# Graph network: one convolution layer and two relational attention layers

A Trainium2 kernel in raw Bass, and a series of changes to it. Each change is traced through the code, then its result is given.

PE sorts the edges by one-hot matmuls into ten buckets of 128 destination nodes, each made of pairs of two 128-edge tiles whose limits are in `bnd`. In every layer Pool gathers source rows from DRAM into the slots of `ring`, SP relays each arrival into `g_in`, DVE builds weighted one-hots in `zw`, and PE accumulates their product with the rows in PSUM. `w_in` tells PE that a one-hot is written and `w_used` tells DVE and Pool that a tile's matmuls are over. In layers 1 and 2 `spread` copies per-node values to edges, and the weights in `al` come from scores, maxima and an exponential. DVE and ACT finish each bucket with bias, normalisation and residual, and SP stores `xs` to `out`.

## The inputs

The reference program's inputs, by name, type and shape:

~~~text
x: float32 [1250, 768]
src: int32 [20000]
dst: int32 [20000]
edge_type_3: int32 [20000]
L0_gnn_W: float32 [768, 768]
L0_gnn_b: float32 [768]
L1_gnn_W1: float32 [3, 768, 768]
L1_gnn_q1: float32 [768, 4]
L1_gnn_k1: float32 [768, 4]
L1_gnn_b1: float32 [768]
L1_gnn_W2: float32 [3, 768, 768]
L1_gnn_q2: float32 [768, 1]
L1_gnn_k2: float32 [768, 1]
L1_gnn_b2: float32 [768]
~~~

## The kernel

This version passes the check below. Parts that the changes do not touch are left out, as marked.

~~~python
from contextlib import ExitStack
import concourse.bass as bass
from concourse import mybir
ALU = mybir.AluOpType
ACT = mybir.ActivationFunctionType
AX = mybir.AxisListType
F32 = mybir.dt.float32
BF16 = mybir.dt.bfloat16
F16 = mybir.dt.float16
I32 = mybir.dt.int32
ds = bass.ds
P = 128
N = 1250
E = 20000
D = 768
R = 3
NT = (N + P - 1) // P
NP_ = NT * P
KT = D // P
LAST = N - (NT - 1) * P
EP, EC = 125, 160
assert EP * EC == E
PAIR = 2 * P
MAXPAIRS = (E + NT * (PAIR - 1)) // PAIR
PAIRS_STEP = 3
NPAIR = R * NT * PAIRS_STEP
KB = 2 * PAIRS_STEP
SPREAD = 4
SPREAD_BANK = 2
MAX_AT = (1, 3, 5, 7, 8, 9)
MAX_STEPS = (R - 1) * len(MAX_AT)
SQ, SM = 32, 8
assert MAX_STEPS >= NT and len(MAX_AT) % 2 == 0
assert NPAIR >= MAXPAIRS + 2
T = 2 * NPAIR
HALF = D // 2
RING = 4
ROW = D + 4
GROUPS_W = {3: 2, 7: 2, 11: 1, 14: 1}
GROUPS_P = (2, 2, 2, 2, 1, 1, 1, 1, 1, 1)
ROUND = 12582912.0
NEG = -1.5e38
EPS_LN = 1e-5
EPS_Z = 1e-16
SLOPE = 0.2
def gnn_kernel(nc, x, src, dst, edge_type, W0, b0, W1, q1, k1, b1, W2, q2, k2, b2, out, debug=None):
    HEADS = {1: 4, 2: 1}
    Wd = {1: W1, 2: W2}
    qd = {1: q1, 2: q2}
    kd = {1: k1, 2: k2}
    bd = {0: b0, 1: b1, 2: b2}
    WIDTH = {0: D + 1, 1: D + HEADS[1], 2: D + HEADS[2]}
    rows = {l: nc.dram_tensor(f"rows{l}", [NP_ if l == 0 else R * NP_, WIDTH[l]], F32).ap() for l in (0, 1, 2)}
    keys = {l: nc.dram_tensor(f"keys{l}", [R * NP_, HEADS[l]], F32).ap() for l in (1, 2)}
    with ExitStack() as ctx:
        def sb(name, shape, dt=F32):
            return ctx.enter_context(nc.sbuf_tensor(name, shape, dt))
        def sem(name):
            return ctx.enter_context(nc.semaphore(name))
        ps = ctx.enter_context(nc.psum_tensor("ps", [P, 8, 512], F32))
# ... lines 61 to 78 left out
        at = [0]
        def temp(words, dt=F32, parts=P):
            v = stf[0:parts, at[0]:at[0] + words]
            at[0] += words
            assert at[0] <= T * P // 2
            return v if dt == F32 else v.bitcast(dt)
# ... lines 85 to 101 left out
        PB = 8
# ... lines 103 to 117 left out
        al = sb("al", [P, T * 4])
        fields = al[:, 0:2 * T].rearrange("p (f c) -> p f c", f=2)
        t_r = al[:, 2 * T:3 * T]
        t_s = al[:, 3 * T:4 * T]
        tl = sb("tl", [P, T])
        idx0 = sb("idx0", [P, T], I32)
        idxr = sb("idxr", [P, T + KB], I32)
        idxs = sb("idxs", [P, 2 * RING], I32)
        kidx = sb("kidx", [P, 2, 2 * PAIRS_STEP], I32)
        rmask = sb("rmask", [P, T, R], BF16)
        tot = sb("tot", [P, NT])
        cnt = sb("cnt", [P, NT])
        pstart = sb("pstart", [P, 2, NT + 6])
        base = sb("base", [P, NT])
        bounds = sb("bounds", [P, NT + 1], I32)
        deg = sb("deg", [P, NT])
        dinv = sb("dinv", [P, NT])
        dinv2 = sb("dinv2", [P, NT])
        stats = sb("stats", [P, 2, 6])
# ... lines 137 to 191 left out
        x1_ready = sem("x1_ready")
        s_w = {l: sem(f"s_w{l}") for l in (1, 2)}
        s_wb = {l: [sem(f"s_wb{l}_{i}") for i in range(2)] for l in (1, 2)}
        stage_in = {l: sem(f"stage_in{l}") for l in (1, 2)}
        stage_out = {l: [sem(f"stage_out{l}_{i}") for i in range(2)] for l in (1, 2)}
        qv_done = sem("qv_done")
        kst_ready, s_keys = sem("kst_ready"), sem("s_keys")
        q16_ready = sem("q16_ready")
        st_tail = sem("st_tail")
        oh_in = sem("oh_in")
        spread_read = sem("spread_read")
        qe_done = {l: sem(f"qe_done{l}") for l in (1, 2)}
        qs_ready = sem("qs_ready")
        k_in = {l: [sem(f"k_in{l}_{i}") for i in range(2)] for l in (1, 2)}
        k_used = {l: sem(f"k_used{l}") for l in (1, 2)}
        k_ix = sem("k_ix")
        al_step = {l: sem(f"al_step{l}") for l in (1, 2)}
        nm_step = {l: sem(f"nm_step{l}") for l in (1, 2)}
        b_used = {l: sem(f"b_used{l}") for l in (1, 2)}
# ... lines 211 to 223 left out
        NW = R * KT
        tbank = [2 * (n % 2) for n in range(NW + NT)] + [4 + 2 * (n % 2) for n in range(2 * NT)]
        def tbuf(n):
            return psf[:, tbank[n] * 512:tbank[n] * 512 + D]
        def load_bounds(eng):
            eng.wait_ge(bounds_ready, 1)
            return [0] + [eng.value_load(bounds[0:1, j:j + 1], min_val=j, max_val=MAXPAIRS) for j in range(1, NT + 1)]
# ... lines 231 to 233 left out
        def _(sp):
# ... lines 235 to 239 left out
            sp.wait_ge(xpad, 1)
            sp.dma_start(xs[0:LAST, NT - 1, :], x[(NT - 1) * P:N, :]).then_inc(s_x[3], 16)
            for a, v in enumerate((qd[1], kd[1])):
                with nc.allow_non_contiguous_dma(reason="small vectors"):
                    sp.dma_start(qk1[:, :, a, :], v.rearrange("(t p) h -> p t h", p=P)).then_inc(s_qk, 16)
            def prepare_load(l, r, buf):
                sp.dma_start(wreg[:, buf, :, :], Wd[l][r].rearrange("(k p) n -> p k n", p=P)).then_inc(wprep_in[buf], 16)
            prepare_load(1, 0, 0)
            prepare_load(1, 1, 1)
            for a, v in enumerate((qd[2], kd[2])):
                sp.dma_start(qkb[:, a, :], v.rearrange("d o -> (d o)").partition_broadcast(P)).then_inc(s_qkb, 16)
            sp.dma_start(bias[:, :], bd[0].partition_broadcast(P)).then_inc(s_bias[0], 16)
            sp.wait_ge(wt_used, KT)
            prepare_load(1, 2, 0)
# ... lines 254 to 259 left out
            for nt in range(NT):
                sp.wait_ge(hw_ready, 2 * nt + 2)
                sp.dma_start(rows[0][nt * P:(nt + 1) * P, 0:D], hw0[:, nt, :]).then_inc(s_rows0, 16)
            sp.wait_ge(dinv_ready, 1)
            with nc.allow_non_contiguous_dma(reason="one column"):
                sp.dma_start(rows[0].rearrange("(t p) d -> p t d", p=P)[:, :, D:D + 1], dinv[:, :].unsqueeze(2)).then_inc(s_rows0, 16)
            bnd = load_bounds(sp)
            groups = (bnd[NT] + (RING - 1)) // RING
            def relay(l):
                sp.sem_inc(g_in[l], 1)
                with sp.Fori(0, groups) as g:
                    for s in range(2 * RING):
                        sp.wait_ge(g_sem[l][s], 16 * (g + 1))
                        sp.sem_inc(g_in[l], 1)
            relay(0)
            def load_weights(l, r):
                sp.dma_start(wreg[:, r % 2, :, :], Wd[l][r].rearrange("(k p) n -> p k n", p=P)).then_inc(s_wb[l][r % 2], 16)
            sp.wait_ge(x1_ready, NT)
            sp.dma_start(bias[:, :], bd[1].partition_broadcast(P)).then_inc(s_bias[1], 16)
            for l in (1, 2):
                if l == 1:
# ... lines 281 to 305 left out
                if l == 1:
                    sp.wait_ge(hn_ready, 3 * NT)
                    sp.dma_start(bias[:, :], bd[2].partition_broadcast(P)).then_inc(s_bias[2], 16)
            for j in range(NT):
                n = P if j < NT - 1 else LAST
                sp.wait_ge(o_ready, j + 1)
                sp.dma_start(out[j * P:j * P + n, :], xs[0:n, j, :]).then_inc(s_out, 16)
            sp.wait_ge(s_out, 16 * NT)
            if debug:
# ... lines 315 to 319 left out
        def _(pool):
            nc.gpsimd.iota(iota_f[:, :], [[1, T]], base=0, channel_multiplier=0, allow_small_or_imprecise_dtypes=True).then_inc(pool_c, 1)
            nc.gpsimd.iota(iota_h[:, :], [[1, T]], base=0, channel_multiplier=0, allow_small_or_imprecise_dtypes=True).then_inc(pool_c, 1)
            nc.gpsimd.iota(iota_p[:, :], [[0, 1]], base=0, channel_multiplier=1, allow_small_or_imprecise_dtypes=True).then_inc(pool_c, 1)
            nc.gpsimd.memset(half[:, :], -0.5).then_inc(pool_c, 1)
            nc.gpsimd.memset(zero16[:, :], 0.0).then_inc(pool_c, 1)
            nc.gpsimd.memset(ones[:, :], 1.0).then_inc(pool_c, 1)
            nc.gpsimd.memset(idxr[:, T:T + KB], 0).then_inc(pool_c, 1)
# ... lines 328 to 332 left out
            with pool.Fori(0, EC // PB) as g:
                pool.wait_ge(tg_in, g * PB + 1)
                nc.gpsimd.tensor_copy(dcol[:, :], dloc[:, ds(g * PB, PB)]).then_inc(dcol_in, 1)
                pool.wait_ge(dcol_in, g + 1)
                pool.sem_inc(turn, 1)
                for b in range(PB):
                    pool.wait_ge(perm_free, g * PB + (b + 1))
                    pool.sem_inc(turn, 1)
                    nc.gpsimd.tensor_scalar(oh_tg[:, b, :], iota_h[0:EP, 0:P], dcol[:, b:b + 1], None, ALU.is_equal).then_inc(tg_in, 1)
            pool.wait_ge(deg_ready, 1)
            nc.gpsimd.tensor_tensor(dinv[:, :], deg[:, :], half[:, :], ALU.pow).then_inc(dinv_ready, 1)
            bnd = load_bounds(pool)
            groups = (bnd[NT] + (RING - 1)) // RING
            def gather_rows(l, idx, ix0):
                with pool.Fori(0, groups) as g:
                    pool.wait_ge(g_in[l], 2 * RING * g + 1)
                    nc.gpsimd.tensor_copy(idxs[:, :], idx[:, ds(g * (2 * RING), 2 * RING)]).then_inc(ix, 1)
                    pool.wait_ge(ix, g + (ix0 + 1))
                    pool.sem_inc(turn, 1)
                    for s in range(2 * RING):
                        if s % 2 == 0:
                            pool.wait_ge(w_used[l], g * (2 * RING) + (s + 2))
                            pool.sem_inc(turn, 1)
                        nc.gpsimd.indirect_dma_start(ring[:, s, 0:WIDTH[l]], None, rows[l], bass.IndirectOffsetOnAxis(idxs[:, s:s + 1], 0)).then_inc(g_sem[l][s], 16)
# ... lines 357 to 363 left out
            for l in (1, 2):
                H = HEADS[l]
                batches2 = (bnd[NT] + (2 * PAIRS_STEP - 1)) // (2 * PAIRS_STEP)
                def ask_keys(hf, batch, n):
                    nc.gpsimd.tensor_copy(kidx[:, hf, :], idxr[:, ds(batch * KB, KB)]).then_inc(k_ix, 1)
                    pool.wait_ge(k_ix, n)
                    pool.sem_inc(turn, 1)
                    for s in range(KB):
                        nc.gpsimd.indirect_dma_start(kb[:, hf, s, 0:H], None, keys[l], bass.IndirectOffsetOnAxis(kidx[:, hf, s:s + 1], 0)).then_inc(k_in[l][hf], 16)
                def score(hf, g):
                    batch = 2 * g + hf
                    pool.wait_ge(k_in[l][hf], 16 * KB * g + 16 * KB)
                    nc.gpsimd.tensor_tensor(atmp[:, 0:KB * H].rearrange("p (c h) -> p c h", h=H), qs[:, ds(batch * (KB * H), KB * H)].rearrange("p (c h) -> p c h", h=H), kb[:, hf, :, 0:H], ALU.add).then_inc(k_used[l], 1)
                    pool.wait_ge(k_used[l], batch + 1)
                    pool.sem_inc(turn, 1)
                    nc.gpsimd.tensor_scalar(btmp[:, 0:KB * H], atmp[:, 0:KB * H], 0.0, SLOPE, ALU.min, ALU.mult).then_inc(b_used[l], 1)
                    nc.gpsimd.tensor_scalar(ctmp[:, 0:KB * H], atmp[:, 0:KB * H], 0.0, None, ALU.max).then_inc(b_used[l], 1)
                    pool.wait_ge(b_used[l], 2 * batch + 2)
                    nc.gpsimd.tensor_tensor(al[:, ds(batch * (KB * H), KB * H)], btmp[:, 0:KB * H], ctmp[:, 0:KB * H], ALU.add).then_inc(al_step[l], PAIRS_STEP)
                    pool.wait_ge(al_step[l], PAIRS_STEP * batch + PAIRS_STEP)
                pool.wait_ge(s_keys, 16 * R * l)
# ... lines 385 to 400 left out
        def _(act):
            def copy_t(n, out_ap, func=ACT.Copy):
                act.wait_ge(t_ready, n + 1)
                return nc.scalar.activation(out_ap, tbuf(n), func)
# ... lines 405 to 410 left out
            for nt in range(NT):
                n = NW + nt
                copy_t(n, hT[:, :, nt * P:(nt + 1) * P], ACT.Relu).then_inc(t_free, 1)
                if nt >= 1:
                    for h in range(2):
                        act.wait_ge(p_ready, 2 * (nt - 1) + h + 1)
                        nc.scalar.activation(hw0[:, nt - 1, h * HALF:(h + 1) * HALF], ps[:, 4 + h, 0:HALF], ACT.Copy).then_inc(hw_ready, 1)
            for h in range(2):
                act.wait_ge(p_ready, 2 * (NT - 1) + h + 1)
                nc.scalar.activation(hw0[:, NT - 1, h * HALF:(h + 1) * HALF], ps[:, 4 + h, 0:HALF], ACT.Copy).then_inc(hw_ready, 1)
            bnd = load_bounds(act)
            act.wait_ge(perm_in, EC)
            for k in range(2 * (SPREAD - 1)):
                nc.scalar.activation(stT[:, ds(bnd[NT] * PAIR + k * P, P)], zero16[:, 0:P], ACT.Copy).then_inc(st_tail, 1)
            with act.Fori(0, bnd[NT]) as i:
                act.wait_ge(st_ready, i + 2)
                nc.scalar.activation(stT[:, ds(i * PAIR, PAIR)], ps[:, ds(i % 2 + 6, 1), 0:P].bitcast(BF16), ACT.Copy).then_inc(st_copied, 1)
            for l in (1, 2):
                H = HEADS[l]
# ... lines 430 to 446 left out
                act.wait_ge(al_ready, l)
                nc.scalar.activation(al[:, 0:T * H], me[:, 0:T * H], ACT.Exp).then_inc(e_ready, 1)
                if l == 1:
                    W = HALF // 2 + 1
                    for j in range(NT):
# ... lines 452 to 459 left out
                        if j >= 1:
                            act.wait_ge(hn_ready, 2 * NT + j)
                        nc.scalar.activation(etmp[:, :], hn[:, j % 2, :], ACT.Relu, scale=-1.0).then_inc(elu_neg, 1)
                        act.wait_ge(elu_neg, j + 1)
                        nc.scalar.activation(etmp[:, :], etmp[:, :], ACT.Exp, scale=-1.0).then_inc(elu_exp, 1)
                        if j >= 2:
                            copy_t(NW + 2 * NT + j - 2, hT[:, :, (j - 2) * P:(j - 1) * P]).then_inc(t_free, 1)
# ... lines 467 to 469 left out
        def _(dve):
            chain = [0]
            def link(ins):
                chain[0] += 1
                ins.then_inc(dve_c, 1)
                dve.wait_ge(dve_c, chain[0])
            V = nc.vector
            V.memset(xs[96:P, NT - 1, :], 0.0).then_inc(xpad, 1)
            dve.wait_ge(pool_c, 7)
            V.tensor_scalar(ident[:, :], iota_f[:, 0:P], iota_p[:, 0:1], None, ALU.is_equal).then_inc(consts, 1)
            V.tensor_scalar(ident16[:, :], iota_f[:, 0:P], iota_p[:, 0:1], None, ALU.is_equal).then_inc(consts, 1)
            V.tensor_scalar(upper[:, :], iota_f[0:EP, 0:P], iota_p[0:EP, 0:1], None, ALU.is_gt).then_inc(consts, 1)
            dve.wait_ge(s_edges, 48)
            link(V.tensor_copy(e_f, e_i))
# ... lines 484 to 522 left out
            def moments(j):
                V.bn_stats(stats[:, 0, :], xs[:, j, 0:HALF])
                link(V.bn_stats(stats[:, 1, :], xs[:, j, HALF:D]))
                link(V.bn_aggr(mv[:, j, :], stats[:, :, :].rearrange("p a c -> p (a c)")))
# ... lines 527 to 533 left out
            dve.wait_ge(rstd_ready, 1)
            def edge_groups(first, count):
                with dve.Fori(first, first + count) as g:
                    for b in range(PB):
                        c = ds(g * PB + b, 1)
                        dve.wait_ge(perm_free, g * PB + (b + 1))
                        V.tensor_scalar(oh_lo[:, b, :], iota_h[0:EP, 0:P], slot_lo[:, c], None, ALU.is_equal)
                        V.tensor_scalar(oh_hi[:, b, 0, :], iota_h[0:EP, :], slot_hi[:, c], field1[:, c], ALU.is_equal, ALU.mult)
                        V.tensor_scalar(oh_hi[:, b, 1, :], iota_h[0:EP, :], slot_hi[:, c], field2[:, c], ALU.is_equal, ALU.mult).then_inc(perm_in, 1)
            def prepare(r):
                dve.wait_ge(wprep_in[1], 16 * (2 + r))
                if r == 0:
                    dve.wait_ge(s_qkb, 32)
                for k in range(KT):
                    for a in range(2):
                        n = (r * KT + k) * 2 + a
                        if n >= 2:
                            dve.wait_ge(ttr, n - 1)
                        V.tensor_tensor_reduce(stage[:, a, 0:D], wreg[:, 1, k, :], qkb[:, a, :], 1.0, 0.0, ALU.mult, ALU.add, wqk[2][:, k, a, r:r + 1]).then_inc(ttr, 1)
                dve.wait_ge(ttr, 2 * KT * (r + 1))
                dve.sem_inc(wq2_done, 1)
            sorted_ = sum(GROUPS_W.values())
            edge_groups(0, sorted_)
            for j in range(NT):
                if j >= 2:
                    dve.wait_ge(t_ready, NW + j - 1)
                V.tensor_scalar(hn[:, j % 2, :], xs[:, j, :], mv[:, j, 0:1], rstd[:, j:j + 1], ALU.subtract, ALU.mult).then_inc(hn_ready, 1)
                edge_groups(sorted_, GROUPS_P[j])
                sorted_ += GROUPS_P[j]
                if j < R:
                    prepare(j)
            V.memset(stage[:, :, :], 1.0)
            dve.wait_ge(perm_free, EC + PB)
            V.tensor_scalar(deg[:, :], ps[:, 7, 0:NT], 1.0, None, ALU.add).then_inc(deg_ready, 1)
            link(V.tensor_copy(fields[:, :, :], ps[:, 6, 0:2 * T].rearrange("p (f c) -> p f c", f=2)))
            link(V.tensor_scalar(t_s[:, :], fields[:, 0, :], -1.0, 0.0, ALU.add, ALU.max))
            V.tensor_copy(idx0[:, :], t_s[:, :])
            link(V.tensor_scalar(t_r[:, :], fields[:, 1, :], 1.0 / P, -(P / 2 + 0.5) / P, ALU.mult, ALU.add))
            link(V.tensor_scalar(t_r[:, :], t_r[:, :], ROUND, None, ALU.add))
            link(V.tensor_scalar(t_r[:, :], t_r[:, :], -ROUND, 0.0, ALU.add, ALU.max))
            link(V.scalar_tensor_tensor(tl[:, :], t_r[:, :], -float(P), fields[:, 1, :], ALU.mult, ALU.add))
            link(V.tensor_scalar(tl[:, :], tl[:, :], -1.0, None, ALU.add))
            for r in range(R):
                V.tensor_scalar(rmask[:, :, r], t_r[:, :], float(r), None, ALU.is_equal)
            link(V.scalar_tensor_tensor(t_s[:, :], t_r[:, :], float(NP_), t_s[:, :], ALU.mult, ALU.add))
            V.tensor_copy(idxr[:, 0:T], t_s[:, :]).then_inc(slots_ready, 1)
            dve.wait_ge(slots_ready, 1)
            bnd = load_bounds(dve)
            groups = (bnd[NT] + (RING - 1)) // RING
            batches2 = (bnd[NT] + (2 * PAIRS_STEP - 1)) // (2 * PAIRS_STEP)
            dve.wait_ge(dinv_ready, 1)
            dve.wait_ge(s_bias[0], 16)
            dve.wait_ge(hw_ready, 2 * NT)
            link(V.tensor_tensor(dinv2[:, :], dinv[:, :], dinv[:, :], ALU.mult))
            for j in range(NT):
                last = V.scalar_tensor_tensor(xs[:, j, :], hw0[:, j, :], dinv2[:, j:j + 1], xs[:, j, :], ALU.mult, ALU.add)
            link(last)
            for j in range(NT):
                last = V.tensor_tensor(xs[:, j, :], xs[:, j, :], bias[:, :], ALU.add)
            link(last)
            def finish0(j):
                dve.wait_ge(w_used[0], 2 * bnd[j + 1] + 2 * RING)
                x2 = xs[:, j, :].rearrange("p (a c) -> p a c", a=2)
                bk = 2 * (j % 2)
                link(V.scalar_tensor_tensor(x2, ps[:, bk:bk + 2, 0:HALF], dinv[:, j:j + 1], x2, ALU.mult, ALU.add))
                dve.sem_inc(acc_free[0], 1)
                dve.sem_inc(x1_ready, 1)
                moments(j)
            for j in range(NT):
                with dve.Fori(bnd[j], bnd[j + 1]) as i:
                    for b in range(2):
                        t = 2 * i + b
                        if b == 0:
                            dve.wait_ge(st_ready, i + 1)
                        V.tensor_scalar(s16[:, b, :], iota_h[:, 0:P], tl[:, ds(t, 1)], None, ALU.is_equal).then_inc(o16_in, 1)
                        dve.wait_ge(g_in[0], t + 2)
                        dve.wait_ge(w_used[0], t + (2 * RING - 1))
                        V.tensor_scalar(zw[:, 0, b, 0, :], iota_f[:, 0:P], tl[:, ds(t, 1)], ring[:, ds((i % RING) * 2 + b, 1), D:D + 1].rearrange("p a c -> p (a c)"), ALU.is_equal, ALU.mult).then_inc(w_in[0], 1)
                if j >= 1:
                    finish0(j - 1)
            finish0(NT - 1)
            V.tensor_scalar(vare[:, :], mv[:, :, 1], EPS_LN, None, ALU.add).then_inc(var_ready, 1)
            def spread_banks(width, stride):
                per = 512 // stride
                for a in range(-(-NPAIR // per)):
                    n = min(per, NPAIR - a * per)
                    c = (SPREAD_BANK + a) * 512
                    v = psf[:, c:c + n * stride].rearrange("p (i x) -> p i x", x=stride)[:, :, 0:2 * width]
                    yield 2 * a * per, 2 * n, v
            for l in (1, 2):
                H = HEADS[l]
                if l == 1:
                    dve.wait_ge(rstd_ready, 2)
                    for j in range(NT):
                        dve.wait_ge(t_ready, NW + NT + j - 1)
                        V.tensor_scalar(hn[:, j % 2, :], xs[:, j, :], mv[:, j, 0:1], rstd[:, j:j + 1], ALU.subtract, ALU.mult).then_inc(hn_ready, 1)
                if l == 2:
                    dve.wait_ge(s_keys, 16 * R)
# ... lines 632 to 641 left out
                dve.sem_inc(q16_ready, 1)
                dve.wait_ge(g_in[l - 1], 2 * RING * groups + 1)
                dve.wait_ge(qe_done[l], 1)
                for t0, n, v in spread_banks(R * H, SQ):
                    for b in range(2):
                        last = V.tensor_tensor(qe[:, 0:T * R * H].rearrange("p (i b r h) -> p b i r h", b=2, r=R, h=H)[:, b, t0 // 2:(t0 + n) // 2],
                                               v.rearrange("p i (b r h) -> p b i r h", b=2, r=R)[:, b],
                                               rmask[:, :, :].rearrange("p (i b) r -> p b i r", b=2)[:, b, t0 // 2:(t0 + n) // 2].unsqueeze(3).to_broadcast([P, n // 2, R, H]), ALU.mult)
                link(last)
                dve.sem_inc(spread_read, 1)
                V.tensor_reduce(qs[:, 0:T * H].rearrange("p (t h) -> p t h", h=H), qe[:, 0:T * R * H].rearrange("p (t r h) -> p t h r", r=R, h=H), AX.X, ALU.add).then_inc(rows_go[l], 1)
                dve.wait_ge(rows_go[l], 1)
                dve.sem_inc(qs_ready, 1)
                if l == 2:
                    dve.wait_ge(s_bias[2], 16)
                    for j in range(NT):
                        last = V.tensor_tensor(xs[:, j, :], xs[:, j, :], bias[:, :], ALU.add)
                    link(last)
                def maxima(j):
                    bk = 4 + 2 * (j % 2)
                    dve.wait_ge(z_done[l], j + 1)
                    V.tensor_reduce(mx[:, j, 0:H], psf[:, bk * 512:bk * 512 + 2 * H * P].rearrange("p (b h e) -> p h b e", b=2, h=H), AX.XY, ALU.max).then_inc(z_read[l], 1)
                def mask(i, b):
                    V.tensor_scalar(negm[:, ds(i % 2, 1), b, :].rearrange("p a c -> p (a c)"), iota_f[:, 0:P], tl[:, ds(2 * i + b, 1)], NEG, ALU.not_equal, ALU.mult).then_inc(nm_step[l], 1)
                dve.sem_inc(m_chain[l], 1)
                for b in range(2):
                    V.tensor_scalar(negm[:, 0, b, :], iota_f[:, 0:P], tl[:, b:b + 1], NEG, ALU.not_equal, ALU.mult).then_inc(nm_step[l], 1)
                for j in range(NT):
                    run = zw[:, j % 2, :, 0:H, :]
# ... lines 671 to 700 left out
                dve.sem_inc(spread_read, 1)
                V.tensor_scalar(me[:, 0:T * H], me[:, 0:T * H], 0.0, None, ALU.min).then_inc(al_ready, 1)
                dve.wait_ge(e_ready, l)
                def sums(j):
                    dve.wait_ge(w_used[l], 2 * bnd[j + 1] + 2 * RING)
                    bk = 2 * (j % 2)
                    W = HALF // 2 + 1
                    if l == 1:
                        zs = ps[:, bk:bk + 2, 0:2 * W].rearrange("p a (b c) -> p a b c", b=2)[:, :, :, W - 1]
                        link(V.tensor_scalar(z[:, 0:4].rearrange("p (a b) -> p a b", a=2), zs, EPS_Z, None, ALU.add))
                    else:
                        link(V.tensor_scalar(z[:, 0:1], ps[:, bk + 1, HALF:HALF + 1], EPS_Z, None, ALU.add))
                    link(V.reciprocal(rz[:, 0:H], z[:, 0:H]))
                def add_bias(j):
                    if j == 0:
                        dve.wait_ge(s_bias[1], 16)
                    dve.wait_ge(divided, j + 1)
                    V.tensor_tensor(hn[:, j % 2, :], hn[:, j % 2, :], bias[:, :], ALU.add).then_inc(elu_in, 1)
                    dve.wait_ge(elu_in, j + 1)
                def elu(j):
                    dve.wait_ge(elu_exp, j + 1)
                    V.scalar_tensor_tensor(hn[:, j % 2, :], etmp[:, :], -1.0, hn[:, j % 2, :], ALU.add, ALU.max).then_inc(hn_ready, 1)
                def residual(j):
                    x2 = xs[:, j, :].rearrange("p (a c) -> p a c", a=2)
                    bk = 2 * (j % 2)
                    V.scalar_tensor_tensor(x2, ps[:, bk:bk + 2, 0:HALF], rz[:, 0:1], x2, ALU.mult, ALU.add).then_inc(o_ready, 1)
                    dve.wait_ge(o_ready, j + 1)
                    dve.sem_inc(acc_free[l], 1)
                dve.sem_inc(w_in[l], 1)
                for j in range(NT + 1):
                    if j < NT:
                        with dve.Fori(bnd[j], bnd[j + 1]) as i:
                            if H > 1:
                                dve.wait_ge(w_in[l], 2 * i + 1)
                                for b in range(2):
                                    V.tensor_scalar(zw[:, 1, b, 0, :], iota_f[:, 0:P], tl[:, ds(2 * i + b, 1)], None, ALU.is_equal).then_inc(oh_in, 1)
                            for b in range(2):
                                t = 2 * i + b
                                dve.wait_ge(w_used[l], t + (2 * RING - 1))
                                if H > 1:
                                    dve.wait_ge(oh_in, t + 1)
                                    last = V.tensor_tensor(zw[:, 0, b, :, :], zw[:, 1, b, 0:1, :].to_broadcast([P, H, P]), al[:, ds(t * H, H)].unsqueeze(2).to_broadcast([P, H, P]), ALU.mult)
                                else:
                                    last = V.tensor_scalar(zw[:, 0, b, 0, :], iota_f[:, 0:P], tl[:, ds(t, 1)], al[:, ds(t, 1)], ALU.is_equal, ALU.mult)
                                last.then_inc(w_in[l], 1)
                    if j >= 1:
                        sums(j - 1)
                        if l == 1:
                            dve.sem_inc(rz_ready, 1)
                            if j >= 2:
                                elu(j - 2)
                            add_bias(j - 1)
                        else:
# ... lines 754 to 757 left out
        def _(pe):
            mm = nc.tensor.matmul
            def transposes(n, tile):
                for k in range(KT):
                    last = nc.tensor.transpose(tbuf(n)[:, k * P:(k + 1) * P], tile(k), ident[:, :])
                last.then_inc(t_ready, 1)
            pe.wait_ge(consts, 3)
            pe.wait_ge(s_qk, 32)
            def wq_tile(n):
                r, k = n // KT, n % KT
                H = HEADS[1]
                pe.wait_ge(t_free, n + 1)
                o = ps[:, 4, 0:KT * 2 * R * H].rearrange("p (k a r h) -> p k a r h", k=KT, a=2, r=R)[:, k, :, r, :]
                for f in range(KT):
                    last = mm(o, wt[n % 2][:, f * P:(f + 1) * P], qk1[:, f, :, :], start=(f == 0), stop=(f == KT - 1))
                last.then_inc(wt_used, 1)
            def sort_group(g):
                c = PB * g
                if g == 0:
                    pe.wait_ge(perm_in, 1)
                    mm(ps[:, 6, 0:2 * T], zero16[0:EP, 0:P], zero16[0:EP, 0:2 * T], start=True, stop=False, skip_group_check=True)
                    mm(ps[:, 7, 0:NT], zero16[0:EP, 0:P], zero16[0:EP, 0:NT], start=True, stop=False, skip_group_check=True)
                for b in range(PB):
                    pe.wait_ge(perm_in, c + b + 1)
                    mm(ps[:, 6, 0:2 * T], oh_lo[:, b, :], oh_hi[:, b, :, :].rearrange("p f c -> p (f c)"), start=False, stop=False, skip_group_check=True)
                    pe.wait_ge(tg_in, c + b + 2)
                    mm(ps[:, 7, 0:NT], oh_tg[:, b, :], bucket[:, :, c + b], start=False, stop=False, skip_group_check=True).then_inc(perm_free, 1)
            sorted_ = 0
            for n in range(NW):
# ... lines 787 to 794 left out
                if n == 1:
                    pe.wait_ge(ranks_in, 1)
                    mm(ps[:, 7, 0:NT], upper[:, :], rowtot, start=True, stop=True)
                    mm(ps[:, 7, NT:2 * NT], ones[:, :], rowtot, start=True, stop=True).then_inc(ranks_out, 1)
                    pe.sem_inc(perm_free, PB)
                for g in range(GROUPS_W.get(n, 0)):
# ... lines 801 to 805 left out
            for nt in range(NT):
# ... lines 807 to 816 left out
                for h in range(2):
                    if nt >= 1:
                        pe.wait_ge(hw_ready, 2 * (nt - 1) + h + 1)
                    for k in range(KT):
                        last = mm(ps[:, 4 + h, 0:HALF], hT[:, k, nt * P:(nt + 1) * P], w0s[:, k, h * HALF:(h + 1) * HALF], start=(k == 0), stop=(k == KT - 1))
# ... lines 822 to 824 left out
            def open_acc(l, j):
                if j >= 2:
                    pe.wait_ge(acc_free[l], j - 1)
                for a in range(2):
                    mm(ps[:, 2 * (j % 2) + a, 0:HALF + 2], zero16[:, 0:P], zero16[:, 0:HALF + 2], start=True, stop=False, skip_group_check=True)
            def spread(parts, width, stride, done):
                first = SPREAD_BANK * 512
                for a in range(-(-NPAIR * stride // 512)):
                    mm(psf[:, first + a * 512:first + (a + 1) * 512], zero16[:, 0:P], zero16[:, 0:512], start=True, stop=True)
                for j in range(NT):
                    with pe.Fori(bnd[j], bnd[j + 1], SPREAD) as i:
                        for k in range(2 * SPREAD):
                            for part in range(3):
                                last = mm(psf[:, ds(i * stride + (first + k // 2 * stride + k % 2 * width), width)], stT[:, ds(i * PAIR + k * P, P)], parts[:, j, part, 0:width], start=(part == 0), stop=(part == 2))
                last.then_inc(done, 1)
            pe.sem_inc(w_used[0], 2 * RING)
            pe.sem_inc(st_copied, 2)
            pe.sem_inc(st_ready, 1)
            for j in range(NT):
                open_acc(0, j)
                with pe.Fori(bnd[j], bnd[j + 1]) as i:
                    pe.wait_ge(o16_in, 2 * i + 2)
                    pe.wait_ge(st_copied, i + 1)
                    for b in range(2):
                        last = nc.tensor.transpose(ps[:, ds(i % 2 + 6, 1), 0:P].bitcast(BF16).rearrange("p o c -> p (o c)")[:, b * P:(b + 1) * P], s16[:, b, :], ident16[:, :])
                    last.then_inc(st_ready, 1)
                    for b in range(2):
                        pe.wait_ge(w_in[0], 2 * i + (b + 1))
                        for a in range(2):
                            last = mm(ps[:, 2 * (j % 2) + a, 0:HALF], zw[:, 0, b, 0, :], ring[:, ds((i % RING) * 2 + b, 1), a * HALF:(a + 1) * HALF].rearrange("p o c -> p (o c)"), start=False, stop=False, skip_group_check=True)
                        last.then_inc(w_used[0], 1)
            for l in (1, 2):
                H = HEADS[l]
# ... lines 858 to 878 left out
                def project(r, nt):
                    for h in range(2):
                        pe.wait_ge(stage_in[l], r * (2 * NT) + (2 * nt + h + 1))
                        for k in range(KT):
                            o = ds(r % 2, 1)
                            last = mm(ps[:, 2 * (nt % 2) + h, 0:HALF], hT[:, k, nt * P:(nt + 1) * P], wreg[:, o, k, h * HALF:(h + 1) * HALF].rearrange("p o c -> p (o c)"), start=(k == 0), stop=(k == KT - 1))
                        last.then_inc(p_ready, 1)
# ... lines 886 to 903 left out
                pe.wait_ge(stage_in[l], 4 + 2 * R * NT)
                spread(m16, H, SM, me_done[l])
                pe.wait_ge(spread_read, 2 * l)
                pe.sem_inc(w_used[l], 2 * RING)
                for j in range(NT + 1):
                    if j < NT:
                        open_acc(l, j)
                        with pe.Fori(bnd[j], bnd[j + 1]) as i:
                            for b in range(2):
                                pe.wait_ge(w_in[l], 2 * i + (b + 2))
                                pe.wait_ge(g_in[l], 2 * i + (b + 2))
                                row = ring[:, ds((i % RING) * 2 + b, 1), :].rearrange("p o c -> p (o c)")
                                W = HALF // 2 + 1
                                if H == 4:
                                    for h in range(H):
                                        last = mm(ps[:, 2 * (j % 2) + h // 2, (h % 2) * W:(h % 2 + 1) * W], zw[:, 0, b, h, :], row[:, h * W:(h + 1) * W], start=False, stop=False, skip_group_check=True)
                                else:
                                    mm(ps[:, 2 * (j % 2), 0:HALF], zw[:, 0, b, 0, :], row[:, 0:HALF], start=False, stop=False, skip_group_check=True)
                                    last = mm(ps[:, 2 * (j % 2) + 1, 0:HALF + 1], zw[:, 0, b, 0, :], row[:, HALF:D + 1], start=False, stop=False, skip_group_check=True)
                                last.then_inc(w_used[l], 1)
                    if l == 1 and j >= 3:
                        for nt in ([j - 3] if j < NT else [j - 3, j - 2, j - 1]):
                            n = NW + 2 * NT + nt
                            pe.wait_ge(hn_ready, 2 * NT + nt + 1)
                            pe.wait_ge(t_free, n - 1)
                            for k in range(KT):
                                last = nc.tensor.transpose(tbuf(n)[:, k * P:(k + 1) * P], hn[:, nt % 2, k * P:(k + 1) * P], ident[:, :])
                            last.then_inc(t_ready, 1)
_INS = ['x', 'src', 'dst', 'edge_type_3', 'L0_gnn_W', 'L0_gnn_b', 'L1_gnn_W1', 'L1_gnn_q1', 'L1_gnn_k1', 'L1_gnn_b1',
        'L1_gnn_W2', 'L1_gnn_q2', 'L1_gnn_k2', 'L1_gnn_b2']
def kernel(**inputs):
# ... lines 935 to 940 left out
    for name in _INS:
        a = _np.ascontiguousarray(inputs[name])
        arrays[f"in_{name}"] = a
        args.append(nc.dram_tensor(f"in_{name}", a.shape, _mybir.dt.from_np(a.dtype), kind="ExternalInput").ap())
    out = nc.dram_tensor("out_x", (N, D), F32, kind="ExternalOutput").ap()
# ... lines 946 to 949 left out
~~~

## The check

Each version is built for the chip and then run in the instruction-level simulator with its race detector on. The run must end, and the outputs must be finite and agree with the reference within bounds. A version can fail by a data race (a PSUM bank conflict among them), a semaphore race, a deadlock, NaN or inf, wrong values, a read of memory that it has not written, or a refusal by the build. The simulator fills memory that was never written with NaN and refuses most reads of bytes that still belong to an earlier tile.

## Change 1, to the kernel above

~~~diff
--- before.py
+++ after.py
@@ -198,7 +198,6 @@
         kst_ready, s_keys = sem("kst_ready"), sem("s_keys")
         q16_ready = sem("q16_ready")
         st_tail = sem("st_tail")
-        oh_in = sem("oh_in")
         spread_read = sem("spread_read")
         qe_done = {l: sem(f"qe_done{l}") for l in (1, 2)}
         qs_ready = sem("qs_ready")
@@ -726,22 +725,14 @@
                     V.scalar_tensor_tensor(x2, ps[:, bk:bk + 2, 0:HALF], rz[:, 0:1], x2, ALU.mult, ALU.add).then_inc(o_ready, 1)
                     dve.wait_ge(o_ready, j + 1)
                     dve.sem_inc(acc_free[l], 1)
-                dve.sem_inc(w_in[l], 1)
                 for j in range(NT + 1):
                     if j < NT:
                         with dve.Fori(bnd[j], bnd[j + 1]) as i:
-                            if H > 1:
-                                dve.wait_ge(w_in[l], 2 * i + 1)
-                                for b in range(2):
-                                    V.tensor_scalar(zw[:, 1, b, 0, :], iota_f[:, 0:P], tl[:, ds(2 * i + b, 1)], None, ALU.is_equal).then_inc(oh_in, 1)
                             for b in range(2):
                                 t = 2 * i + b
                                 dve.wait_ge(w_used[l], t + (2 * RING - 1))
-                                if H > 1:
-                                    dve.wait_ge(oh_in, t + 1)
-                                    last = V.tensor_tensor(zw[:, 0, b, :, :], zw[:, 1, b, 0:1, :].to_broadcast([P, H, P]), al[:, ds(t * H, H)].unsqueeze(2).to_broadcast([P, H, P]), ALU.mult)
-                                else:
-                                    last = V.tensor_scalar(zw[:, 0, b, 0, :], iota_f[:, 0:P], tl[:, ds(t, 1)], al[:, ds(t, 1)], ALU.is_equal, ALU.mult)
+                                for h in range(H):
+                                    last = V.tensor_scalar(zw[:, 0, b, h, :], iota_f[:, 0:P], tl[:, ds(t, 1)], al[:, ds(t * H + h, 1)], ALU.is_equal, ALU.mult)
                                 last.then_inc(w_in[l], 1)
                     if j >= 1:
                         sums(j - 1)
@@ -910,7 +901,7 @@
                         open_acc(l, j)
                         with pe.Fori(bnd[j], bnd[j + 1]) as i:
                             for b in range(2):
-                                pe.wait_ge(w_in[l], 2 * i + (b + 2))
+                                pe.wait_ge(w_in[l], 2 * i + (b + 1))
                                 pe.wait_ge(g_in[l], 2 * i + (b + 2))
                                 row = ring[:, ds((i % RING) * 2 + b, 1), :].rearrange("p o c -> p (o c)")
                                 W = HALF // 2 + 1
~~~

The change builds each head's weighted one-hot in `zw` directly with one `tensor_scalar` per head, dropping `oh_in`, the shared one-hot and the initial `w_in[l]` increment, and lowers the PE threshold by one. Two things are to be checked: whether `w_in[l]` reaches `2 * i + (b + 1)` only after all H writes of that tile, and whether `w_used[l]` keeps `zw[:, 0, b]` from being overwritten before its matmuls.

With H = 4 in layer 1, DVE issues four `tensor_scalar` writes into `zw[:, 0, b, h, :]` for tile t = 2i + b, each scaled by `al[:, ds(t * H + h, 1)]`, and `last.then_inc(w_in[l], 1)` sits on the fourth. VectorE's queue is strict FIFO, and the passing kernel already counts on a later DVE op's increment to cover the ops before it: `edge_groups` puts `perm_in` on the third of three writes, and PE reads all of them. The fourth write's completion therefore covers the other three. With one increment per tile and no initial one, `w_in[l]` is t + 1 after tile t, which is PE's `2 * i + (b + 1)`. In layer 2 H is 1 and the single write carries the increment.

PE starts `w_used[l]` at 8 and adds one on each tile's last matmul; matmuls complete in program order. Before tile t DVE waits for `t + (2 * RING - 1)`, that is t + 7: the initial 8 plus the t - 1 tiles from 0 to t - 2. Tile t - 2 is the previous holder of half b, so its reads are over before the first head is written.

Verdict: it passes the check.

Result: the version passed the check.

## Change 2, to the kernel above

~~~diff
--- before.py
+++ after.py
@@ -34,7 +34,7 @@
 assert NPAIR >= MAXPAIRS + 2
 T = 2 * NPAIR
 HALF = D // 2
-RING = 4
+RING = 3
 ROW = D + 4
 GROUPS_W = {3: 2, 7: 2, 11: 1, 14: 1}
 GROUPS_P = (2, 2, 2, 2, 1, 1, 1, 1, 1, 1)
@@ -835,8 +835,8 @@
                     with pe.Fori(bnd[j], bnd[j + 1], SPREAD) as i:
                         for k in range(2 * SPREAD):
                             for part in range(3):
-                                last = mm(psf[:, ds(i * stride + (first + k // 2 * stride + k % 2 * width), width)], stT[:, ds(i * PAIR + k * P, P)], parts[:, j, part, 0:width], start=(part == 0), stop=(part == 2))
-                last.then_inc(done, 1)
+                                mm(psf[:, ds(i * stride + (first + k // 2 * stride + k % 2 * width), width)], stT[:, ds(i * PAIR + k * P, P)], parts[:, j, part, 0:width], start=(part == 0), stop=(part == 2))
+                mm(psf[:, first + NPAIR * stride:first + NPAIR * stride + 8], zero16[:, 0:P], zero16[:, 0:8], start=True, stop=True).then_inc(done, 1)
             pe.sem_inc(w_used[0], 2 * RING)
             pe.sem_inc(st_copied, 2)
             pe.sem_inc(st_ready, 1)
~~~

The change sets `RING` to 3 and moves the `done` increment in `spread` from the last matmul in the loop to an added zero matmul after it. Two things are to be checked: whether the added matmul's columns of `psf` hold nothing that `spread_banks` yields, and whether the index slices, `g_in` counts and `w_used` counts agree for six slots in `ring`.

`spread_banks` yields 90 pairs from column 1024 of `psf`. With `SQ` = 32 it takes five full banks and ten pairs of bank 7, ending before 1024 + 2880 = 3904. With `SM` = 8 it ends before 1024 + 720 = 1744, in bank 3. The added matmul writes the eight columns from `first + NPAIR * stride`, 3904 or 1744, just past that end and inside 4096. Its `start=True` clears has_written bits in the bank but no data, as the Trainium skill's page "PSUM — Partial Sum Buffer" states. It stands after all loops and runs once; matmuls complete in program order, so `done` covers them all.

Group g copies `idx` columns 6g to 6g + 5, and slot s takes tile t = 6g + s; readers use `(i % RING) * 2 + b`, the same s. At most 88 pairs make 30 groups, 180 columns, which is T. The relay starts `g_in` at 1, so tile t brings it to t + 2, the readers' threshold. `w_used` starts at 6: the gather's 6g + s + 2 covers the slots' former tiles, and DVE's t + 5 covers tile t - 2.

Verdict: it passes the check.

Result: the version passed the check.

## Change 3, on top of change 2

~~~diff
--- before.py
+++ after.py
@@ -34,10 +34,10 @@
 assert NPAIR >= MAXPAIRS + 2
 T = 2 * NPAIR
 HALF = D // 2
-RING = 3
+RING = 4
 ROW = D + 4
-GROUPS_W = {3: 2, 7: 2, 11: 1, 14: 1}
-GROUPS_P = (2, 2, 2, 2, 1, 1, 1, 1, 1, 1)
+GROUPS_W = {n: 1 for n in range(3, 18, 2)}
+GROUPS_P = (1, 1, 1, 2, 1, 2, 1, 1, 1, 1)
 ROUND = 12582912.0
 NEG = -1.5e38
 EPS_LN = 1e-5
@@ -562,6 +562,11 @@
                 sorted_ += GROUPS_P[j]
                 if j < R:
                     prepare(j)
+                if j == 0:
+                    dve.wait_ge(s_bias[0], 16)
+                if j >= R:
+                    for k in range(2 * (j - R), min(2 * (j - R) + 2, j)) if j < NT - 1 else range(2 * (j - R), NT):
+                        V.tensor_tensor(xs[:, k, :], xs[:, k, :], bias[:, :], ALU.add)
             V.memset(stage[:, :, :], 1.0)
             dve.wait_ge(perm_free, EC + PB)
             V.tensor_scalar(deg[:, :], ps[:, 7, 0:NT], 1.0, None, ALU.add).then_inc(deg_ready, 1)
@@ -582,14 +587,10 @@
             groups = (bnd[NT] + (RING - 1)) // RING
             batches2 = (bnd[NT] + (2 * PAIRS_STEP - 1)) // (2 * PAIRS_STEP)
             dve.wait_ge(dinv_ready, 1)
-            dve.wait_ge(s_bias[0], 16)
             dve.wait_ge(hw_ready, 2 * NT)
             link(V.tensor_tensor(dinv2[:, :], dinv[:, :], dinv[:, :], ALU.mult))
             for j in range(NT):
                 last = V.scalar_tensor_tensor(xs[:, j, :], hw0[:, j, :], dinv2[:, j:j + 1], xs[:, j, :], ALU.mult, ALU.add)
-            link(last)
-            for j in range(NT):
-                last = V.tensor_tensor(xs[:, j, :], xs[:, j, :], bias[:, :], ALU.add)
             link(last)
             def finish0(j):
                 dve.wait_ge(w_used[0], 2 * bnd[j + 1] + 2 * RING)
@@ -606,7 +607,8 @@
                         if b == 0:
                             dve.wait_ge(st_ready, i + 1)
                         V.tensor_scalar(s16[:, b, :], iota_h[:, 0:P], tl[:, ds(t, 1)], None, ALU.is_equal).then_inc(o16_in, 1)
-                        dve.wait_ge(g_in[0], t + 2)
+                        if b == 0:
+                            dve.wait_ge(g_in[0], t + 3)
                         dve.wait_ge(w_used[0], t + (2 * RING - 1))
                         V.tensor_scalar(zw[:, 0, b, 0, :], iota_f[:, 0:P], tl[:, ds(t, 1)], ring[:, ds((i % RING) * 2 + b, 1), D:D + 1].rearrange("p a c -> p (a c)"), ALU.is_equal, ALU.mult).then_inc(w_in[0], 1)
                 if j >= 1:
@@ -730,6 +732,7 @@
                 for j in range(NT + 1):
                     if j < NT:
                         with dve.Fori(bnd[j], bnd[j + 1]) as i:
+                            dve.wait_ge(g_in[l], 2 * i + 3)
                             if H > 1:
                                 dve.wait_ge(w_in[l], 2 * i + 1)
                                 for b in range(2):
@@ -911,7 +914,6 @@
                         with pe.Fori(bnd[j], bnd[j + 1]) as i:
                             for b in range(2):
                                 pe.wait_ge(w_in[l], 2 * i + (b + 2))
-                                pe.wait_ge(g_in[l], 2 * i + (b + 2))
                                 row = ring[:, ds((i % RING) * 2 + b, 1), :].rearrange("p o c -> p (o c)")
                                 W = HALF // 2 + 1
                                 if H == 4:
~~~

The change restores `RING` to 4, redistributes the sort groups, moves the layer-0 bias adds into the `hn` loop, and makes DVE wait on `g_in` per pair in place of PE. Two things are to be checked: whether the ranges of `k` give every tile of `xs` its bias exactly once, and whether PE's wait on `w_in[l]` implies that the `ring` rows it reads have landed.

In the `hn` loop the adds begin at j = 3. That trip takes `k` 0 and 1, and j = 4 takes 2 and 3. At j = 5 the range is 4 to `min(6, 5)`, so only 4 is taken. At j = 6, 7 and 8 the ranges are (6, 6), (8, 7) and (10, 8), all empty, and j = 9 takes `range(2 * (j - R), NT)`, which is (12, 10), empty too. The start moves two tiles per trip while the stop is capped at j, so the range overtakes itself. Tiles 5 to 9 are never named, and the loop that added `bias` to all ten tiles is deleted.

The `ring` order holds. DVE's `g_in[l]` wait for 2i + 3 is met when tile 2i + 1 has landed, and it precedes both multiplies of pair i. With the initial increment, tile t's multiply brings `w_in[l]` to t + 2, PE's threshold. The sort groups number 8 + 12 = 20, which is `EC // PB`.

Rows 640 to 1249 of `xs` leave layer 0 without `b0`; the later layers and the residual carry that into `out`, which is wrong.

Verdict: it gives wrong values.

Result: the version gave wrong values.

~~~text
output 0 (1250, 768): relative error 6.135e-02 (under 2e-2 is asked for); farthest at (997, 710): 1.067395567893982 for 0.737510085105896
~~~

## Change 4, on top of change 2

~~~diff
--- before.py
+++ after.py
@@ -34,7 +34,7 @@
 assert NPAIR >= MAXPAIRS + 2
 T = 2 * NPAIR
 HALF = D // 2
-RING = 3
+RING = 4
 ROW = D + 4
 GROUPS_W = {3: 2, 7: 2, 11: 1, 14: 1}
 GROUPS_P = (2, 2, 2, 2, 1, 1, 1, 1, 1, 1)
@@ -910,7 +910,7 @@
                         open_acc(l, j)
                         with pe.Fori(bnd[j], bnd[j + 1]) as i:
                             for b in range(2):
-                                pe.wait_ge(w_in[l], 2 * i + (b + 2))
+                                pe.wait_ge(w_in[l], 2 * i + (b + 1))
                                 pe.wait_ge(g_in[l], 2 * i + (b + 2))
                                 row = ring[:, ds((i % RING) * 2 + b, 1), :].rearrange("p o c -> p (o c)")
                                 W = HALF // 2 + 1
@@ -921,8 +921,8 @@
                                     mm(ps[:, 2 * (j % 2), 0:HALF], zw[:, 0, b, 0, :], row[:, 0:HALF], start=False, stop=False, skip_group_check=True)
                                     last = mm(ps[:, 2 * (j % 2) + 1, 0:HALF + 1], zw[:, 0, b, 0, :], row[:, HALF:D + 1], start=False, stop=False, skip_group_check=True)
                                 last.then_inc(w_used[l], 1)
-                    if l == 1 and j >= 3:
-                        for nt in ([j - 3] if j < NT else [j - 3, j - 2, j - 1]):
+                    if l == 1 and j >= 2:
+                        for nt in ([j - 2] if j < NT else [j - 2, j - 1]):
                             n = NW + 2 * NT + nt
                             pe.wait_ge(hn_ready, 2 * NT + nt + 1)
                             pe.wait_ge(t_free, n - 1)
~~~

The change sets `RING` to 4, lowers PE's `w_in[l]` threshold by one, and issues the layer-1 transposes of `hn` one iteration earlier. Two things are to be checked: whether `w_in[l]` at `2 * i + (b + 1)` implies that `zw[:, 0, b]` is written for that tile, and whether the earlier wait on `hn_ready` can always be met by `elu` without a circular wait.

`dve.sem_inc(w_in[l], 1)` runs before DVE's bucket loops, when no tile has been written. Each tile's multiply into `zw[:, 0, b]` then adds one, so tile t = 2i + b brings `w_in[l]` to t + 2. PE now waits for `2 * i + (b + 1)`, that is t + 1, a value reached by tile t - 1's multiply. For the first tile the awaited value is 1, which the bare `sem_inc` supplies. PE's other wait, on `g_in[l]`, is fed by SP's relay of gathers and says nothing about DVE's multiply for tile t. In layer 1 PE's first matmul can therefore read `zw[:, 0, 0, 0, :]` while DVE's `tensor_tensor` for that tile is still to come or under way. This is a read of `zw` with no order behind its write.

The earlier transposes close no circle. At trip j PE has issued bucket j before it waits on `hn_ready` for `elu(j - 2)`. DVE reaches that call after its own bucket j and `sums(j - 1)`, whose `w_used` counts come from matmuls that PE has already issued, and `add_bias(j - 2)` was issued a trip earlier. The fault is the threshold, and it is a data race on `zw`.

Verdict: it fails with a data race.

Result: the version failed with a data race.

~~~text
RaceCondition: Single-core race (core 0)
READ(zw) without proper synchronization with prior op WRITE(zw) which is DVE instruction #1958, but this READ is only synchronized with DVE instructions through #1955.
Prior Instruction I-5935 : DVE TensorTensor out=[dt.float32@zw_set:[[2048, 128], [1, 512]]] in=[dt.float32@zw_set+1024:[[2048, 128], [0, 4], [1, 128]], dt.float32@al_set:R[DVE_tmp_5938][[720, 128], [1, 4], [0, 128]]] op=AluOpType.mult  update:S[w_in1]++1
Current Instruction I-12965 :  PE Matmult out=[dt.float32@ps_set:[[4096, 128], [1, 193]]] in=[dt.float32@ring_set:R[PE_tmp_12963][[6176, 128], [1, 193]], dt.float32@zw_set:[[2048, 128], [1, 128]]] start_tensor_calc=False stop_tensor_calc=False tile_size=(128, 128) tile_position=(0, 0) 
~~~

## Change 5, on top of change 1

~~~diff
--- before.py
+++ after.py
@@ -580,23 +580,17 @@
             bnd = load_bounds(dve)
             groups = (bnd[NT] + (RING - 1)) // RING
             batches2 = (bnd[NT] + (2 * PAIRS_STEP - 1)) // (2 * PAIRS_STEP)
-            dve.wait_ge(dinv_ready, 1)
-            dve.wait_ge(s_bias[0], 16)
-            dve.wait_ge(hw_ready, 2 * NT)
-            link(V.tensor_tensor(dinv2[:, :], dinv[:, :], dinv[:, :], ALU.mult))
-            for j in range(NT):
-                last = V.scalar_tensor_tensor(xs[:, j, :], hw0[:, j, :], dinv2[:, j:j + 1], xs[:, j, :], ALU.mult, ALU.add)
-            link(last)
-            for j in range(NT):
-                last = V.tensor_tensor(xs[:, j, :], xs[:, j, :], bias[:, :], ALU.add)
-            link(last)
             def finish0(j):
                 dve.wait_ge(w_used[0], 2 * bnd[j + 1] + 2 * RING)
-                x2 = xs[:, j, :].rearrange("p (a c) -> p a c", a=2)
+                if j == 0:
+                    dve.wait_ge(dinv_ready, 1)
+                    dve.wait_ge(s_bias[0], 16)
                 bk = 2 * (j % 2)
-                link(V.scalar_tensor_tensor(x2, ps[:, bk:bk + 2, 0:HALF], dinv[:, j:j + 1], x2, ALU.mult, ALU.add))
+                link(V.scalar_tensor_tensor(etmp[:, :].rearrange("p (a c) -> p a c", a=2), hw0[:, j, :].rearrange("p (a c) -> p a c", a=2), dinv[:, j:j + 1], ps[:, bk:bk + 2, 0:HALF], ALU.mult, ALU.add))
                 dve.sem_inc(acc_free[0], 1)
-                dve.sem_inc(x1_ready, 1)
+                link(V.scalar_tensor_tensor(xs[:, j, :], etmp[:, :], dinv[:, j:j + 1], xs[:, j, :], ALU.mult, ALU.add))
+                V.tensor_tensor(xs[:, j, :], xs[:, j, :], bias[:, :], ALU.add).then_inc(x1_ready, 1)
+                dve.wait_ge(x1_ready, j + 1)
                 moments(j)
             for j in range(NT):
                 with dve.Fori(bnd[j], bnd[j + 1]) as i:
~~~

The change moves the layer-0 self term and bias add into `finish0`, computes through `etmp`, and drops the early pass over `xs` with its `hw_ready` wait. Two things are to be checked: whether `hw0[:, j, :]` is completely written and still intact when `finish0(j)` reads it, and whether `etmp` is free for DVE throughout layer 0.

ACT makes twenty copies into `hw0`, each adding one to `hw_ready`. SP's store loop waits for `2 * nt + 2`, up to 20, and only then does its stream reach `relay(0)`, which makes every increment of `g_in[0]`. DVE waits for `g_in[0]` at t + 2 in each tile, and `load_bounds` declares `min_val=j`, so bucket 0 holds at least one pair. `finish0(0)` follows that bucket's loop, so all twenty copies precede it. After its relay SP stops at `sp.wait_ge(x1_ready, NT)`. The tenth count comes from the final add of `finish0(9)`, behind every read of `hw0` and of `bias`, so SP's later loads, that of `bias` among them, follow too.

ACT writes `etmp` in the layer-1 loop behind `act.wait_ge(al_ready, l)`, and DVE raises `al_ready` only after its whole layer-0 loop. Within `finish0` both uses of `etmp` are under `link`: the write is complete before the read, and the read before the next tile's write. `acc_free[0]` rises after the PSUM read. The value is (`hw0`·`dinv` + sum)·`dinv` + `xs` + `bias`, the same formula.

Verdict: it passes the check.

Result: the version passed the check.

## Change 6, on top of change 1

~~~diff
--- before.py
+++ after.py
@@ -582,7 +582,6 @@
             batches2 = (bnd[NT] + (2 * PAIRS_STEP - 1)) // (2 * PAIRS_STEP)
             dve.wait_ge(dinv_ready, 1)
             dve.wait_ge(s_bias[0], 16)
-            dve.wait_ge(hw_ready, 2 * NT)
             link(V.tensor_tensor(dinv2[:, :], dinv[:, :], dinv[:, :], ALU.mult))
             for j in range(NT):
                 last = V.scalar_tensor_tensor(xs[:, j, :], hw0[:, j, :], dinv2[:, j:j + 1], xs[:, j, :], ALU.mult, ALU.add)
~~~

The change deletes DVE's wait on `hw_ready` before the pass that adds `hw0` times `dinv2` into `xs`. Two things are to be checked: whether DVE's remaining waits imply that ACT has finished every copy into `hw0` before that pass reads it, and whether the stores to `rows[0]` and the gathers behind `g_in[0]` stay ordered after those copies by their own waits.

ACT makes twenty copies into `hw0`, two per tile, each adding one to `hw_ready`; the last two stand after its loop, behind `p_ready` 19 and 20. DVE reaches its pass through `perm_free` at `EC + PB`, the bucket limits, `dinv_ready` and `s_bias[0]`. `perm_free` comes from PE's sorting matmuls, and PE's own waits, `2 * (nt - 1) + h + 1`, end at 16 for nt = 8 and at 18 for nt = 9. `dinv_ready` follows Pool's wait on `deg_ready`, which DVE itself raises. The DMA behind `s_bias[0]` is issued ahead of SP's `hw_ready` waits, and ACT loads the bucket limits only after its copies.

The path through PE thus orders at most 18 copies, and 16 if the last sort matmul stands before PE's waits at nt = 9, while the pass reads all ten tiles `hw0[:, j, :]`. ACT can still be writing halves of the last tiles when `scalar_tensor_tensor` reads them, a race on that buffer.

SP keeps its own waits for `2 * nt + 2` before each store, and `relay(0)` stands behind them, so `rows[0]` and the gathers are ordered. DVE's read alone is not.

Verdict: it fails with a data race.

Result: the version failed with a data race.

~~~text
RaceCondition: Single-core race (core 0)
READ(wreg) without proper synchronization with prior op WRITE(wreg) which is Activation instruction #46, but this READ is only synchronized with Activation instructions through #44.
Prior Instruction I-1260 : ACT Activation wait:S[p_ready]>=17 out=[dt.float32@wreg_set+6144:[[9216, 128], [1, 384]]] in=[dt.float32@ps_set+2048:[[4096, 128], [1, 384]], 0, 1, 0] func=ActivationFunctionType.Copy  update:S[hw_ready]++1
[cut]
~~~

## Change 7, on top of change 5

~~~diff
--- before.py
+++ after.py
@@ -198,6 +198,7 @@
         kst_ready, s_keys = sem("kst_ready"), sem("s_keys")
         q16_ready = sem("q16_ready")
         st_tail = sem("st_tail")
+        oh_in = sem("oh_in")
         spread_read = sem("spread_read")
         qe_done = {l: sem(f"qe_done{l}") for l in (1, 2)}
         qs_ready = sem("qs_ready")
@@ -719,14 +720,22 @@
                     V.scalar_tensor_tensor(x2, ps[:, bk:bk + 2, 0:HALF], rz[:, 0:1], x2, ALU.mult, ALU.add).then_inc(o_ready, 1)
                     dve.wait_ge(o_ready, j + 1)
                     dve.sem_inc(acc_free[l], 1)
+                dve.sem_inc(w_in[l], 1)
                 for j in range(NT + 1):
                     if j < NT:
                         with dve.Fori(bnd[j], bnd[j + 1]) as i:
+                            if H > 1:
+                                dve.wait_ge(w_in[l], 2 * i + 1)
+                                for b in range(2):
+                                    V.tensor_scalar(zw[:, 1, b, 0, :], iota_f[:, 0:P], tl[:, ds(2 * i + b, 1)], None, ALU.is_equal).then_inc(oh_in, 1)
                             for b in range(2):
                                 t = 2 * i + b
                                 dve.wait_ge(w_used[l], t + (2 * RING - 1))
-                                for h in range(H):
-                                    last = V.tensor_scalar(zw[:, 0, b, h, :], iota_f[:, 0:P], tl[:, ds(t, 1)], al[:, ds(t * H + h, 1)], ALU.is_equal, ALU.mult)
+                                if H > 1:
+                                    dve.wait_ge(oh_in, t + 1)
+                                    last = V.tensor_tensor(zw[:, 0, b, :, :], zw[:, 1, b, 0:1, :].to_broadcast([P, H, P]), al[:, ds(t * H, H)].unsqueeze(2).to_broadcast([P, H, P]), ALU.mult)
+                                else:
+                                    last = V.tensor_scalar(zw[:, 0, b, 0, :], iota_f[:, 0:P], tl[:, ds(t, 1)], al[:, ds(t, 1)], ALU.is_equal, ALU.mult)
                                 last.then_inc(w_in[l], 1)
                     if j >= 1:
                         sums(j - 1)
@@ -895,7 +904,7 @@
                         open_acc(l, j)
                         with pe.Fori(bnd[j], bnd[j + 1]) as i:
                             for b in range(2):
-                                pe.wait_ge(w_in[l], 2 * i + (b + 1))
+                                pe.wait_ge(w_in[l], 2 * i + (b + 2))
                                 pe.wait_ge(g_in[l], 2 * i + (b + 2))
                                 row = ring[:, ds((i % RING) * 2 + b, 1), :].rearrange("p o c -> p (o c)")
                                 W = HALF // 2 + 1
~~~

The change brings back the shared one-hot in `zw[:, 1, b, 0, :]`, multiplied by broadcast `al` for all heads, with `oh_in`, an initial `w_in[l]` increment and a PE threshold higher by one. Two things are to be checked: whether the initial increment and PE's `2 * i + (b + 2)` describe the same tile, and whether each one-hot is rewritten only after the previous pair's multiplies have read it.

`dve.sem_inc(w_in[l], 1)` runs once per layer, before the bucket loops, and every tile's write into `zw[:, 0, b]` adds one. After tile t = 2i + b the count is t + 2, which is PE's `2 * i + (b + 2)`. For the first tile PE wants 2, so the bare increment does not let it through. In layer 2 H is 1, and the single `tensor_scalar` takes the multiply's place with the same count. Overwriting half b is held by `w_used[l]` at t + 7: PE's initial 8 plus tiles 0 to t - 2, the last of which held that half.

The one-hots of pair i are written after `dve.wait_ge(w_in[l], 2 * i + 1)`. That value is the initial 1 plus 2i completed multiplies, so both multiplies of pair i - 1 have finished reading `zw[:, 1, b, 0, :]`. Each one-hot adds one to `oh_in`, and the multiply of tile t waits for t + 1, so its own one-hot is complete. Only layer 1 has H > 1, so `oh_in` counts from 0 just once. The broadcast product gives each head `al` where the node matches and 0 elsewhere.

Verdict: it passes the check.

Result: the version passed the check.

## Change 8, on top of change 5

~~~diff
--- before.py
+++ after.py
@@ -198,6 +198,7 @@
         kst_ready, s_keys = sem("kst_ready"), sem("s_keys")
         q16_ready = sem("q16_ready")
         st_tail = sem("st_tail")
+        oh_in = sem("oh_in")
         spread_read = sem("spread_read")
         qe_done = {l: sem(f"qe_done{l}") for l in (1, 2)}
         qs_ready = sem("qs_ready")
@@ -645,11 +646,6 @@
                 V.tensor_reduce(qs[:, 0:T * H].rearrange("p (t h) -> p t h", h=H), qe[:, 0:T * R * H].rearrange("p (t r h) -> p t h r", r=R, h=H), AX.X, ALU.add).then_inc(rows_go[l], 1)
                 dve.wait_ge(rows_go[l], 1)
                 dve.sem_inc(qs_ready, 1)
-                if l == 2:
-                    dve.wait_ge(s_bias[2], 16)
-                    for j in range(NT):
-                        last = V.tensor_tensor(xs[:, j, :], xs[:, j, :], bias[:, :], ALU.add)
-                    link(last)
                 def maxima(j):
                     bk = 4 + 2 * (j % 2)
                     dve.wait_ge(z_done[l], j + 1)
@@ -719,14 +715,22 @@
                     V.scalar_tensor_tensor(x2, ps[:, bk:bk + 2, 0:HALF], rz[:, 0:1], x2, ALU.mult, ALU.add).then_inc(o_ready, 1)
                     dve.wait_ge(o_ready, j + 1)
                     dve.sem_inc(acc_free[l], 1)
+                dve.sem_inc(w_in[l], 1)
                 for j in range(NT + 1):
                     if j < NT:
                         with dve.Fori(bnd[j], bnd[j + 1]) as i:
+                            if H > 1:
+                                dve.wait_ge(w_in[l], 2 * i + 1)
+                                for b in range(2):
+                                    V.tensor_scalar(zw[:, 1, b, 0, :], iota_f[:, 0:P], tl[:, ds(2 * i + b, 1)], None, ALU.is_equal).then_inc(oh_in, 1)
                             for b in range(2):
                                 t = 2 * i + b
                                 dve.wait_ge(w_used[l], t + (2 * RING - 1))
-                                for h in range(H):
-                                    last = V.tensor_scalar(zw[:, 0, b, h, :], iota_f[:, 0:P], tl[:, ds(t, 1)], al[:, ds(t * H + h, 1)], ALU.is_equal, ALU.mult)
+                                if H > 1:
+                                    dve.wait_ge(oh_in, t + 1)
+                                    last = V.tensor_tensor(zw[:, 0, b, :, :], zw[:, 1, b, 0:1, :].to_broadcast([P, H, P]), al[:, ds(t * H, H)].unsqueeze(2).to_broadcast([P, H, P]), ALU.mult)
+                                else:
+                                    last = V.tensor_scalar(zw[:, 0, b, 0, :], iota_f[:, 0:P], tl[:, ds(t, 1)], al[:, ds(t, 1)], ALU.is_equal, ALU.mult)
                                 last.then_inc(w_in[l], 1)
                     if j >= 1:
                         sums(j - 1)
@@ -820,8 +824,8 @@
                     with pe.Fori(bnd[j], bnd[j + 1], SPREAD) as i:
                         for k in range(2 * SPREAD):
                             for part in range(3):
-                                last = mm(psf[:, ds(i * stride + (first + k // 2 * stride + k % 2 * width), width)], stT[:, ds(i * PAIR + k * P, P)], parts[:, j, part, 0:width], start=(part == 0), stop=(part == 2))
-                last.then_inc(done, 1)
+                                mm(psf[:, ds(i * stride + (first + k // 2 * stride + k % 2 * width), width)], stT[:, ds(i * PAIR + k * P, P)], parts[:, j, part, 0:width], start=(part == 0), stop=(part == 2))
+                mm(psf[:, first + NPAIR * stride:first + NPAIR * stride + 8], zero16[:, 0:P], zero16[:, 0:8], start=True, stop=True).then_inc(done, 1)
             pe.sem_inc(w_used[0], 2 * RING)
             pe.sem_inc(st_copied, 2)
             pe.sem_inc(st_ready, 1)
@@ -895,7 +899,7 @@
                         open_acc(l, j)
                         with pe.Fori(bnd[j], bnd[j + 1]) as i:
                             for b in range(2):
-                                pe.wait_ge(w_in[l], 2 * i + (b + 1))
+                                pe.wait_ge(w_in[l], 2 * i + (b + 2))
                                 pe.wait_ge(g_in[l], 2 * i + (b + 2))
                                 row = ring[:, ds((i % RING) * 2 + b, 1), :].rearrange("p o c -> p (o c)")
                                 W = HALF // 2 + 1
~~~

The change brings back the shared one-hot with `oh_in`, moves the `done` increment in `spread` to an added zero matmul, and deletes the layer-2 add of `bias` into `xs`. Two things are to be checked: whether `b2` still enters `xs` before `out` is stored, and whether the added matmul's columns of `psf` lie outside those that `spread_banks` yields.

SP loads `bd[2]` into `bias` and signals `s_bias[2]`. In the version it starts from, DVE waits for that in layer 2 and adds `bias` to each of the ten tiles `xs[:, j, :]`, once each; this is how `b2` enters. The change deletes the wait and the loop. `residual` computes `ps` times `rz` plus `xs`, with no bias operand, and increments `o_ready`, on which SP stores `xs[0:n, j, :]` to `out`. `add_bias` does not replace the loop: it waits for `s_bias[1]`, writes `hn`, and is called under `if l == 1`. Every output row therefore lacks the layer-2 bias.

The added matmul is harmless. `spread_banks` ends before 1024 + 90 · 32 = 3904 or 1024 + 90 · 8 = 1744, and the eight zero columns begin there. It runs once after the loops, and matmuls complete in program order, so `done` follows them all.

The one-hot counts agree as well: the initial increment and tile t's write make t + 2, which PE awaits. Nothing races or stalls; the values in `out` are wrong by `b2`.

Verdict: it gives wrong values.

Result: the version gave wrong values.

~~~text
output 0 (1250, 768): relative error 9.126e-02 (under 2e-2 is asked for); farthest at (1052, 258): 1.88889741897583 for 2.2441978454589844
~~~
